# A change to a kernel

A Trainium2 kernel in raw Bass. Each change is traced through the code before it is run; then its result is given, and at the end why.

## The kernel

This version passes the check below. Parts that the changes do not touch are left out, as marked.

~~~python
from contextlib import ExitStack
import numpy as np
import concourse.bass as bass
from concourse import mybir
F32 = mybir.dt.float32
BF16 = mybir.dt.bfloat16
ALU = mybir.AluOpType
ACT = mybir.ActivationFunctionType
AX_X = mybir.AxisListType.X
P = 128
HEADS = 8
HD = P // HEADS
TAPS = 7
EXPERTS = 8
HID = 64
T = 1024
NT = T // P
HALF = 512
TPH = HALF // P
EPS = 1e-5
BIG = 3.0e38
PRE = 512
VPRE = 64
LOW = -1
TERMS = [128, 512, 256, 0, 1, 2, 4, 8, 16, 32, 64, LOW]
NM = len(TERMS)
M_LOW = TERMS.index(LOW)
M_128 = TERMS.index(128)
M_TILES = TERMS.index(512)
M_SHIFT = TERMS.index(1)
SHIFTS = TERMS[M_SHIFT:M_LOW]
# ... lines 32 to 38 stand in the diff
CH = 5
N_DMA = 16
SHIFT_ROWS = 112
N_SHIFT_DMA = 16 * sum(3 if P - off > SHIFT_ROWS else 2 for off in SHIFTS)
N_PSA_FULL, N_PSA_FREE = 16, 14
PSA_V_TOK, PSA_FK_TOK, PSA_SCORES, PSA_SCORES_T, PSA_X, PSA_K, PSA_Q, PSA_V = range(8)
PSA_AHEAD = 2 * 4
N_PRODUCTS = (4, 8, 11)
# ... lines 47 to 53 stand in the diff
N_GATE_STEPS = 24
LAST_BANKS = (0, 1, 2, 3, 0, 1, 2, 0)
LAST_GATE_STEPS = (12, 15, 18, 21)
def upto(b, per_batch, n):
    return b * per_batch + n
def filled(b, use, half):
    return upto(b, N_PSA_FULL, PSA_AHEAD + 2 * use + half + 1)
def psF_bank(u, use):
    return upto(u, N_FRONT + N_HIDDEN, use) % 2
def freed(b, use, half):
    return upto(b, N_PSA_FREE, PSA_AHEAD + 2 * (use - (use > PSA_SCORES_T)) + half + 1)
class Chain:
    def __init__(self, sem, per_batch):
        self.sem, self.per_batch = sem, per_batch
    def start(self, eng, b):
        self.eng, self.b, self.n = eng, b, 0
    def __call__(self, ins):
        self.n += 1
        ins.then_inc(self.sem, 1)
        self.eng.wait_ge(self.sem, upto(self.b, self.per_batch, self.n))
    def done(self):
        assert self.n == self.per_batch, (self.n, self.per_batch)
def block_kernel(nc, x, Wqkv, Wo, conv_w, gate_W, W1, b1, W2, b2, Ws1, bs1, Ws2, bs2, route_scale, out):
    B = x.shape[0]
    x_tok = x.rearrange("b (j p) c -> b p j c", p=P)
    out_tok = out.rearrange("b (j p) c -> b p j c", p=P)
    with ExitStack() as ctx:
# ... lines 81 to 84 left out
        def sem(name):
            return ctx.enter_context(nc.semaphore(name))
        ctx.enter_context(nc.allow_non_contiguous_dma(reason="small bias vectors"))
        ident = sb("ident", [P, P])
# ... lines 89 to 97 left out
        neg_half = sb("neg_half", [P, NT])
        wqkv = sb("wqkv", [P, 3 * P])
        wo = sb("wo", [P, P])
        cw = sb("cw", [P, TAPS])
# ... lines 102 to 107 left out
        x_in = sb("x_in", [P, NT, P])
        x_res = sb("x_res", [P, NT, P])
        xn = sb("xn", [P, NT, P])
        x2 = sb("x2", [P, NT, P])
        xn3 = sb("xn3", [P, NT, P])
        fk_tok = sb("fk_tok", [P, NT, P])
# ... lines 114 to 117 left out
        var1, rstd1, nmr1 = sb("var1", [P, NT]), sb("rstd1", [P, NT]), sb("nmr1", [P, NT])
# ... lines 119 to 128 left out
        xnT = [sb(f"xnT{i}", [P, T]) for i in range(2)]
        kT = sb("kT", [P, PRE + T])
        vT = sb("vT", [P, VPRE + T])
        qT = sb("qT", [P, T])
# ... lines 133 to 136 left out
        prods = sb("prods", [P, 2 * QUADS, T])
        convT = [sb(f"convT{i}", [P, T]) for i in range(2)]
        tapT = [sb(f"tapT{i}", [P, T]) for i in range(3)]
# ... lines 140 to 146 left out
        x3T = sb("x3T", [P, T])
        gate_shared = sb("gate_shared", [P, T])
# ... lines 149 to 153 left out
        hid = sb("hid", [P, CH, T])
        y_out = sb("y_out", [P, NT, P])
        psA = psum("psA", [P, 2, HALF])
        psG = psum("psG", [P, 2, HALF])
        psH = psum("psH", [P, HALF])
        psY = psum("psY", [P, HALF])
        psF = psum("psF", [P, 2, HALF])
        wqkv_ld, conv_ld, wo_ld, ffn_ld = sem("wqkv_ld"), sem("conv_ld"), sem("wo_ld"), sem("ffn_ld")
        x_in_ld, x_res_ld, out_stored = sem("x_in_ld"), sem("x_res_ld"), [sem(f"out_stored{h}") for h in range(2)]
        pool_set, zeros_set, consts_ready = sem("pool_set"), sem("zeros_set"), sem("consts_ready")
        ident_ready = sem("ident_ready")
        w_zeroed, w_means, w_centred = sem("w_zeroed"), sem("w_means"), sem("w_centred")
        stats1 = sem("stats1")
        bn_done = sem("bn_done")
        first_step, first_var = sem("first_step"), sem("first_var")
        first_rstd, first_normed = sem("first_rstd"), sem("first_normed")
        ln1_ready, ln2_ready, ln3_ready, ln4_ready = sem("ln1_ready"), sem("ln2_ready"), sem("ln3_ready"), sem("ln4_ready")
        ln1_step, ln2_step, ln3_step, ln4_step = sem("ln1_step"), sem("ln2_step"), sem("ln3_step"), sem("ln4_step")
        xn_ready = sem("xn_ready")
        psA_full, psA_free, scores_read = sem("psA_full"), sem("psA_free"), sem("scores_read")
        k_feat, q_feat = sem("k_feat"), sem("q_feat")
        fk_ready, fq_ready = sem("fk_ready"), sem("fq_ready")
        kv_summed, kv_ready = sem("kv_summed"), sem("kv_ready")
        prod_ready, group_summed = sem("prod_ready"), sem("group_summed")
        logit_ready, prob_ready, softmax_step = sem("logit_ready"), sem("prob_ready"), sem("softmax_step")
# ... lines 179 to 185 stand in the diff
        hidden_full, hidden_free = sem("hidden_full"), sem("hidden_free")
        gates_turned, shared_ready = sem("gates_turned"), sem("shared_ready")
        gate_spread, gated = sem("gate_spread"), sem("gated")
        gate_step, gT_ready, experts_summed = sem("gate_step"), sem("gT_ready"), sem("experts_summed")
        ss4_ready, out_scaled = sem("ss4_ready"), sem("out_scaled")
# ... lines 191 to 206 stand in the diff
            if u < 2 * B - 1:
                return psF[:, psF_bank(u, use), :]
            return psY[:] if use == C4 else psH[:]
# ... lines 210 to 221 left out
        def output_tile(u, n):
            return (psH if u == 2 * B - 1 and n >= TPH // 2 else outputs(u))[:, bass.ts(n, P)]
        def end_parts(u):
            return [range(0, TPH // 2), range(TPH // 2, TPH)] if u == 2 * B - 1 else [range(TPH)]
        def turned_gates(u):
            return (psG[0:24, 1, :] if u < 2 * B - 1 else psH[0:24, :]).bitcast(BF16)[:, 0:HALF]
# ... lines 228 to 234 stand in the diff
            sp.dma_start(x_res[:], x_tok[0]).then_inc(x_res_ld, 16)
            sp.wait_ge(w_zeroed, 2)
            sp.dma_start(w1[:, 0:EXPERTS * HID].rearrange("d (e h) -> d e h", e=EXPERTS),
                         W1.rearrange("e d h -> d e h")).then_inc(ffn_ld, 16)
            sp.dma_start(w1[:, 4 * P:4 * P + EXPERTS], gate_W).then_inc(ffn_ld, 16)
            sp.dma_start(w1[:, 4 * P + HID:5 * P], Ws1).then_inc(ffn_ld, 16)
            sp.dma_start(w2[:, 0:4, :], W2.rearrange("(c e) h n -> (e h) c n", e=2)).then_inc(ffn_ld, 16)
            for part in range(3):
                sp.dma_start(w2[8 * part:8 * part + 8, 4, :], b2).then_inc(ffn_ld, 16)
            sp.dma_start(w2[24:25, 4, :], bs2.rearrange("(a n) -> a n", a=1)).then_inc(ffn_ld, 16)
            sp.dma_start(w2[HID:P, 4, :], Ws2).then_inc(ffn_ld, 16)
            sp.dma_start(b1c[:], b1.rearrange("(c e) h -> (e h) c", e=2)).then_inc(ffn_ld, 16)
# ... lines 247 to 253 stand in the diff
                sp.dma_start(x_res[:], x_tok[b]).then_inc(x_res_ld, 16)
            def shift_v(b):
                sp.wait_ge(psA_free, freed(b, PSA_V_TOK, 1))
                for n, off in enumerate(SHIFTS):
                    rows = min(SHIFT_ROWS, P - off)
                    sp.dma_start(v_shift[off:off + rows, n], v_tok[0:rows]).then_inc(v_shifted, 16)
                    if off + rows < P:
                        sp.dma_start(v_shift[off + rows:P, n], v_tok[rows:P - off]).then_inc(v_shifted, 16)
                    sp.dma_start(v_shift[0:off, n, 1:NT], v_tok[P - off:P, 0:NT - 1]).then_inc(v_shifted, 16)
            def store(u):
                for part in end_parts(u):
                    sp.wait_ge(out_ready[u % 2], upto(u // 2, TPH, part[-1] + 1))
                    tiles = slice(u % 2 * TPH + part[0], u % 2 * TPH + part[-1] + 1)
                    sp.dma_start(out_tok[u // 2][:, tiles], y_out[:, tiles]).then_inc(out_stored[u % 2], 16)
# ... lines 268 to 283 left out
        def _(pool):
# ... lines 285 to 294 left out
            def constants():
# ... lines 296 to 309 left out
                nc.gpsimd.memset(vT[:, 0:VPRE], 0.0).then_inc(consts_ready, 1)
            def more_constants():
                for m, off in enumerate(TERMS):
# ... lines 313 to 315 left out
                    else:
                        nc.gpsimd.affine_select(out=v, in_=v, compare_op=ALU.is_ge, fill=-BIG, base=-off,
                                                pattern=[[P, NT], [0, HEADS]], channel_multiplier=1)
                for n, off in enumerate(SHIFTS):
# ... lines 320 to 325 stand in the diff
                                            pattern=[[-2, 4], [-1, 2], [0, HID]],
                                            channel_multiplier=1).then_inc(pool_set, 1)
                    pool.wait_ge(pool_set, 4 + part)
                nc.gpsimd.memset(neg_half[0:1, 0:1], -0.5).then_inc(consts_ready, 1)
            def rstd_of(var, src, scale, rstd, step, value, cols):
                nc.gpsimd.tensor_scalar(var[:, cols], src, scale, EPS, ALU.mult, ALU.add).then_inc(step, 1)
                pool.wait_ge(step, value)
                return nc.gpsimd.tensor_tensor(rstd[:, cols], var[:, cols], neg_half[:, cols], ALU.pow)
            def first_rstds():
                for half in range(2):
                    cols = slice(half * TPH, (half + 1) * TPH)
# ... lines 337 to 366 left out
            def ln2(u):
                pool.wait_ge(ss2_ready, u + 1)
                cols = slice(u % 2 * TPH, (u % 2 + 1) * TPH)
                rstd_of(var2, ss2[:, cols], 1.0 / P, rstd2, ln2_step, u + 1, cols).then_inc(ln2_ready, 1)
            def ln3(u):
                pool.wait_ge(ss3_ready, u + 1)
                cols = slice(u % 2 * TPH, (u % 2 + 1) * TPH)
                rstd_of(var3, ss3[:, cols], 1.0 / P, rstd3, ln3_step, upto(u, 2, 1), cols).then_inc(ln3_step, 1)
                pool.wait_ge(ln3_step, upto(u, 2, 2))
                nc.gpsimd.tensor_tensor(nmr3[:, cols], neg_mean[:, u // 2 % 3, cols], rstd3[:, cols],
                                        ALU.mult).then_inc(ln3_ready, 1)
            def ln4(u):
                if u == 2 * B - 1:
                    pool.wait_ge(out_ready[1], upto(B - 1, TPH, 0))
                for i, part in enumerate(end_parts(u)):
                    pool.wait_ge(ss4_ready, u + 1 + i)
                    cols = slice(u % 2 * TPH + part[0], u % 2 * TPH + part[-1] + 1)
                    rstd_of(var4, ss4[:, cols], 1.0 / P, rstd4, ln4_step, u + 1 + i, cols).then_inc(ln4_ready, 1)
            def add_residual(u):
                tiles = slice(0, TPH)
                pool.wait_ge(out_scaled, u // 2 + 1)
                nc.gpsimd.tensor_tensor(y_out[:, tiles, :], y_out[:, tiles, :], x2[:, tiles, :],
                                        ALU.add).then_inc(out_ready[0], TPH)
# ... lines 390 to 395 stand in the diff
                if ffn:
                    ln2(u1)
                if 2 <= b < B:
                    ln4(u0 - 1)
                if attn and b:
# ... lines 401 to 403 left out
                if ffn and attn:
                    ln3(u1)
                if attn and b:
                    sum_taps_third(b)
# ... lines 408 to 413 stand in the diff
                    sum_taps_first(b + 1)
                if attn:
                    ln3(2 * b)
                if not attn:
# ... lines 418 to 422 left out
        def _(act):
            def copy(dst, src):
                return nc.scalar.activation(dst, src, ACT.Copy)
            def evacuate(b, use, half, dst):
# ... lines 427 to 440 stand in the diff
                for half in range(2):
                    evacuate(b - 1, PSA_X, half, xnT[b % 2][:, bass.ts(half, HALF)])
            def evacuate_k(b):
                for half in range(2):
                    evacuate(b - 1, PSA_K, half, kT[:, PRE + half * HALF:PRE + (half + 1) * HALF])
            def evacuate_q(b):
                for half in range(2):
                    evacuate(b - 1, PSA_Q, half, qT[:, bass.ts(half, HALF)])
            def evacuate_v(b):
                for half in range(2):
                    evacuate(b - 1, PSA_V, half, vT[:, VPRE + half * HALF:VPRE + (half + 1) * HALF])
            def scale_taps(b, taps):
                for tap in taps:
# ... lines 454 to 461 stand in the diff
                        act.wait_ge(fk_ready, upto(b, 1, 1))
                    elif tap == 5:
                        act.wait_ge(fq_ready, upto(b, 1, 1))
                    elif tap == 6:
# ... lines 466 to 477 stand in the diff
            def token_major_v(b):
                act.wait_ge(terms_ready, upto(b, NT, 0))
                for half in range(2):
# ... lines 481 to 487 stand in the diff
            def exponentials(b):
                act.wait_ge(logit_ready, upto(b, 1, 1))
                nc.scalar.activation(prob[:], prob[:], ACT.Exp, scale=float(HD) ** -0.5).then_inc(prob_ready, 1)
# ... lines 491 to 494 left out
            def norm2(u):
                act.wait_ge(y_ready, u + 1)
                for n, j in enumerate(unit_tiles(u)):
                    last = nc.scalar.activation(squares[:, j, :], attended(u % 2)[:, bass.ts(n, P)], ACT.Square,
                                                accum_out=ss2[:, j:j + 1])
                last.then_inc(ss2_ready, 1)
            def norm3_squares(u):
                for n, j in enumerate(unit_tiles(u)):
                    act.wait_ge(x2_ready, upto(u, TPH, n + 1))
                    last = nc.scalar.activation(squares[:, j, :], x2_of(u)[:, j, :], ACT.Square,
                                                bias=neg_mean[:, u // 2 % 3, j:j + 1], accum_out=ss3[:, j:j + 1])
                last.then_inc(ss3_ready, 1)
            def normalise3(u):
                act.wait_ge(ln3_ready, u + 1)
                for j in unit_tiles(u):
                    last = nc.scalar.activation(xn3[:, j, :], x2_of(u)[:, j, :], ACT.Identity, bias=nmr3[:, j:j + 1],
                                                scale=rstd3[:, j:j + 1])
# ... lines 512 to 523 left out
            def hidden(u, chunks):
                if u == 0:
                    act.wait_ge(ffn_ld, N_FFN_LD)
                for c in chunks:
                    act.wait_ge(hidden_full, upto(u, N_HIDDEN, c + 1))
                    nc.scalar.activation(hid[:, c, half_cols(u)], hidden_bank(u, c), ACT.Gelu,
                                         bias=b1c[:, c:c + 1]).then_inc(hidden_free, 1)
            def shared_hidden(u):
                nc.scalar.activation(hid[HID:P, 4, half_cols(u)], gate_shared[HID:P, half_cols(u)], ACT.Gelu,
                                     bias=bs1c[HID:P, :]).then_inc(shared_ready, 1)
# ... lines 534 to 539 left out
            def norm4(u):
# ... lines 541 to 543 left out
                for i, part in enumerate(end_parts(u)):
                    act.wait_ge(experts_summed, u + 1 + i)
                    for n in part:
                        j = unit_tiles(u)[n]
                        last = nc.scalar.activation(kept[:, n, :], output_tile(u, n), ACT.Square,
                                                    accum_out=ss4[:, j:j + 1])
                    last.then_inc(ss4_ready, 1)
            def scale_outputs(u):
                if u >= 2:
                    act.wait_ge(out_stored[0], upto(u // 2, N_DMA, 0))
                act.wait_ge(ln4_ready, u + 1)
                for j in range(TPH):
# ... lines 556 to 575 stand in the diff
                        gate_logits(u0)
                    if b:
                        scale_taps(b, range(5, TAPS))
                    if ffn:
                        norm3_squares(u1)
                        hidden(u0, range(0, 2))
# ... lines 582 to 589 stand in the diff
                        shared_hidden(u0)
                        gates_expert_major(u0)
                        gate_rows(u0)
                        evacuate_x3(u1)
# ... lines 594 to 599 stand in the diff
                    if ffn:
                        hidden(u1, range(0, 2))
                    if ffn:
                        norm4(u0)
                    if more:
# ... lines 605 to 607 left out
                    if ffn:
                        hidden(u1, range(2, 4))
                        shared_hidden(u1)
# ... lines 611 to 617 stand in the diff
                        nc.scalar.activation(table_load[:], neg_half[:, 0:1], ACT.Exp)
                        norm2(2 * b + 1)
                        normalise3(2 * b)
                    if more:
                        evacuate_v(b + 1)
# ... lines 623 to 651 left out
        def _(dve):
            nc.vector.memset(w1[:, 4 * P:5 * P], 0.0).then_inc(w_zeroed, 1)
            nc.vector.memset(w2[:, 4, :], 0.0).then_inc(w_zeroed, 1)
            nc.vector.memset(hid[0:32, 4, :], 1.0)
# ... lines 656 to 664 stand in the diff
                        last = nc.vector.bn_stats(bn[:, j, :], x_in[:, j, :])
                    first_chain(last)
                    for j in tiles:
                        last = nc.vector.bn_aggr(mv[:, j, :], bn[:, j, :])
                    first_chain(last)
                    nc.vector.tensor_scalar(var1[:, cols], mv[:, cols, 1], EPS, None, ALU.add).then_inc(first_var, 1)
                for half in range(2):
                    cols = slice(half * TPH, (half + 1) * TPH)
                    dve.wait_ge(first_rstd, half + 1)
# ... lines 674 to 685 stand in the diff
                dve.wait_ge(bn_done, upto(b - 1, 1, 1))
                for j in range(NT):
                    last = nc.vector.bn_aggr(mv[:, j, :], bn[:, j, :])
                last.then_inc(stats1, 1)
            def centre_weights():
                dve.wait_ge(consts_ready, 1)
                nc.vector.tensor_copy(identb[:], ident[:])
                dve.wait_ge(wo_ld, 16)
                nc.vector.tensor_reduce(row_mean[:, 0:1], wo[:], AX_X, ALU.add)
                dve.wait_ge(ffn_ld, N_FFN_LD)
                nc.vector.tensor_reduce(row_mean[:, 1:1 + CH], w2[:], AX_X, ALU.add).then_inc(w_means, 1)
                dve.wait_ge(w_means, 1)
                nc.vector.tensor_scalar(row_mean[:], row_mean[:], 1.0 / P, None, ALU.mult).then_inc(w_means, 1)
                dve.wait_ge(w_means, 2)
                nc.vector.tensor_scalar(wo[:], wo[:], row_mean[:, 0:1], None, ALU.subtract)
                nc.vector.tensor_tensor(w2[:], w2[:], row_mean[:, 1:1 + CH].unsqueeze(2).to_broadcast([P, CH, P]),
                                        ALU.subtract).then_inc(w_centred, 1)
            def key_features(b):
                dve.wait_ge(k_feat, upto(b, 1, 1))
                nc.vector.scalar_tensor_tensor(out=fkT[:], in0=kexp[:], scalar=1.0, in1=fkT[:], op0=ALU.min,
                                               op1=ALU.add, accum_out=ksum[:]).then_inc(fk_ready, 1)
            def query_features(b):
                dve.wait_ge(q_feat, upto(b, 1, 1))
# ... lines 709 to 723 stand in the diff
                nc.vector.tensor_scalar(ksum_sel[:, 16:16 + HEADS], head_sel[:], ksum[:], None, ALU.mult)
                beside(0)
                dve.wait_ge(kv_summed, upto(b, 1, 1))
                nc.vector.tensor_tensor(kv[:], psY[:, 0:P], head_mask[:], ALU.mult).then_inc(kv_ready, 1)
                beside(1)
            def softmax_logits(b):
                dve.wait_ge(psA_full, filled(b, PSA_SCORES_T, 1))
# ... lines 731 to 753 left out
            def weigh_low(b):
                dve.wait_ge(low_ready, upto(b, 1, 1))
                for half, src in enumerate((psH, psY)):
                    tiles = slice(half * TPH, (half + 1) * TPH)
# ... lines 758 to 762 left out
            def weigh(b, j, beside):
# ... lines 764 to 768 left out
                def term(m0, m1, src):
                    w = prob[:, j, m0:m1, :].unsqueeze(3).to_broadcast([P, m1 - m0, HEADS, HD])
                    dst = terms[:, j % TERM_BUFS, m0:m1, :].rearrange("p m (h d) -> p m h d", d=HD)
# ... lines 772 to 778 left out
                    term(M_128, M_128 + 1, v_tok[:, j - 1:j, :])
# ... lines 780 to 801 stand in the diff
                b, half = u // 2, u % 2
                dve.wait_ge(x_res_ld, upto(b, N_DMA, 16))
# ... lines 804 to 806 left out
                for j in range(half * TPH, (half + 1) * TPH):
                    nc.vector.scalar_tensor_tensor(out=x2_of(u)[:, j, :], in0=attended(half)[:, bass.ts(j % TPH, P)],
                                                   scalar=rstd2[:, j:j + 1],
                                                   in1=x_res[:, j, :], op0=ALU.mult, op1=ALU.add).then_inc(x2_ready, 1)
                    beside(j % TPH)
            def gates(u, steps):
# ... lines 813 to 815 left out
                tt, ts, red = nc.vector.tensor_tensor, nc.vector.tensor_scalar, nc.vector.tensor_reduce
                rec, copy = nc.vector.reciprocal, nc.vector.tensor_copy
# ... lines 818 to 876 left out
            def gate_hidden(u, chunks):
                cols = bass.ts(u % 2, HALF)
# ... lines 879 to 884 left out
            def finish(u):
                if u >= 2:
                    dve.wait_ge(out_stored[u % 2], upto(u // 2, N_DMA, 0))
                for i, part in enumerate(end_parts(u)):
                    dve.wait_ge(ln4_ready, u + 1 + i)
                    for n in part:
                        j = u % 2 * TPH + n
                        nc.vector.scalar_tensor_tensor(out=y_out[:, j, :], in0=output_tile(u, n), scalar=rstd4[:, j:j + 1],
                                                       in1=x2_of(u)[:, j, :], op0=ALU.mult,
                                                       op1=ALU.add).then_inc(out_ready[u % 2], 1)
            first_norm()
            dve.wait_ge(consts_ready, 1)
            dve.wait_ge(zeros_set, 1)
            for b in range(B + 1):
                attn, ffn, more = b < B, b >= 1, b < B - 1
                u0, u1 = 2 * b - 2, 2 * b - 1
# ... lines 901 to 914 stand in the diff
                            gates(u, (first + n,))
                    return beside
                if attn and not more:
                    products(b, 2)
                if attn and b >= 2:
# ... lines 920 to 922 left out
                if more:
                    products(b, 2, gate_step_of(u0, 0))
# ... lines 925 to 938 stand in the diff
                    weigh_low(b)
# ... lines 940 to 966 left out
        def _(pe):
            def claim_psA(b, use, half):
# ... lines 969 to 986 stand in the diff
                for half in range(2):
                    claim_psA(b, use, half)
# ... lines 989 to 996 stand in the diff
                project(b - 1, PSA_Q, 0)
            def project_v(b):
                project(b - 1, PSA_V, 2)
            def token_major_v(b):
                turn(b, PSA_V_TOK, lambda j: vT[:, VPRE + j * P:VPRE + (j + 1) * P])
            def token_major_fk(b):
                pe.wait_ge(fk_ready, upto(b, 1, 1))
                turn(b, PSA_FK_TOK, lambda j: fkT[:, bass.ts(j, P)])
            def linear_state(b, first):
                if not first:
                    pe.wait_ge(x2_ready, upto(b, NT, -TPH))
                pe.wait_ge(psA_free, freed(b, PSA_FK_TOK, 1))
                for j in range(NT):
                    ins = pe.matmul(psY[:, 0:P], fk_tok[:, j, :], v_tok[:, j, :], start=(j == 0), stop=(j == NT - 1))
# ... lines 1011 to 1016 stand in the diff
                for half in range(2):
                    if s == 0:
                        claim_psA(b, PSA_SCORES, half)
                    cols = bass.ts(half, HALF)
                    for q in range(QUADS):
                        off = TERMS[SLOTS * q + s]
                        none = off == 512 and half == 0
                        if none:
                            continue
                        low = off == LOW
                        ins = pe.matmul(psA[32 * q:32 * q + 32, half, :], ksum_sel[:] if low else slot_sel[:, s, :],
                                        fqT[:, cols] if low else prods[:, QUADS * (s % 2) + q, cols],
                                        start=(s == 0), stop=(s == 2))
                    if s == 2:
                        ins.then_inc(psA_full, 1)
                if s < 2:
                    ins.then_inc(group_summed, 1)
            def turn_scores(b):
                turn(b, PSA_SCORES_T, lambda j: scoresT[:, bass.ts(j, P)])
            def low(b):
# ... lines 1037 to 1039 left out
                for j in range(NT):
                    dst = (psY if j // TPH else psH)[:, bass.ts(j % TPH, P)]
# ... lines 1042 to 1111 left out
            def gates_expert_major(u):
# ... lines 1113 to 1115 left out
                dst = turned_gates(u)
                for n in range(TPH):
                    ins = pe.transpose(dst[:, bass.ts(n, P)], gparts[:, n].rearrange("p a e -> p (a e)"), identb[:])
# ... lines 1119 to 1124 stand in the diff
                        pe.wait_ge(gT_ready, u + 1)
                    if c >= 2 or u == 2 * B - 1:
                        pe.wait_ge(gated, upto(u, 4, c - 1))
                    pe.matmul(psG[:, c % 2, :], gate_sel[:, c, :], gT[:, u % 2, :], start=True, stop=True).then_inc(gate_spread, 1)
            def experts_out(u, tiles=range(TPH)):
# ... lines 1130 to 1144 left out
            def keep_busy(n, bank=psH):
                for k in range(n):
                    pe.transpose(bank[:, bass.ts(k % TPH, P)], ident[:], ident[:])
            pe.wait_ge(ident_ready, 1)
# ... lines 1149 to 1176 stand in the diff
                    turn_scores(b)
                    if ffn:
# ... lines 1179 to 1192 left out
                    if more:
                        project_k(b + 1)
                    if ffn:
                        hidden(u1, range(0, 2))
                    if b == 0:
# ... lines 1198 to 1203 stand in the diff
                                hidden(u1, range(2, 4))
                            if j == 4:
# ... lines 1206 to 1270 left out
~~~

## The check

Each version is built for the chip and then run in the instruction-level simulator with its race detector on. The run must end, and the outputs must be finite and agree with the reference within bounds. A version can fail by a data race, a semaphore race, a deadlock, NaN or inf, wrong values, a read of memory that it has not written, or a refusal by the build. The simulator fills memory that was never written with NaN and refuses most reads of bytes that still belong to an earlier tile.

## Change 1, to the kernel above

~~~diff
--- before.py
+++ after.py
@@ -32,7 +32,9 @@
 NV = M_LOW
 SLOTS, QUADS = 3, 4
 TERM_BUFS = 4
-WARM_UP = 28
+WARM_UP = 20
+FIRST_FILL_SUM, FIRST_FILL_TERMS = 20, 24
+POOL_PRODUCTS = ((0, 3), (1, 3), (2, 2))
 FILL_SUM = 12
 FILL_FRONT = 5
 FILL_X3, FILL_C4, FILL_LOGITS = 10, 4, 8
@@ -47,7 +49,6 @@
 N_SOFTMAX_STEPS = 5
 N_FIRST_STEPS = 4
 N_SUMS, N_SIDE = 4, 2
-N_CONV_STEPS = TAPS
 N_FRONT = 3
 N_HIDDEN = 4
 X3, C4, LOGITS = range(N_FRONT)
@@ -179,7 +180,8 @@
         v_shifted, low_ready, low_used = sem("v_shifted"), sem("low_ready"), sem("low_used")
         terms_ready, terms_summed = sem("terms_ready"), sem("terms_summed")
         tap_scaled, sums_added, side_added = sem("tap_scaled"), sem("sums_added"), sem("side_added")
-        conv_step = sem("conv_step")
+        first_ld, first_xn = [sem(f"first_ld{h}") for h in range(2)], [sem(f"first_xn{h}") for h in range(2)]
+        first_turned, first_products, first_taps, first_added = sem("first_turned"), sem("first_products"), sem("first_taps"), sem("first_added")
         hT_ready, y_ready = sem("hT_ready"), sem("y_ready")
         ss2_ready, x2_ready, ss3_ready, xn3_ready = sem("ss2_ready"), sem("x2_ready"), sem("ss3_ready"), sem("xn3_ready")
         front_full, front_free = sem("front_full"), sem("front_free")
@@ -191,16 +193,21 @@
         out_ready = [sem(f"out_ready{h}") for h in range(2)]
         softmax_chain = Chain(softmax_step, N_SOFTMAX_STEPS)
         first_chain = Chain(first_step, N_FIRST_STEPS)
-        conv_chain = Chain(conv_step, N_CONV_STEPS)
         def bank(tile):
             return tile // TPH, bass.ts(tile % TPH, P)
+        def first_bank(use, half):
+            return {PSA_K: psA, PSA_Q: psF, PSA_V: psG, PSA_FK_TOK: psF}[use][:, half, :]
+        def first_count(use, half):
+            return 7 + half if use == PSA_V else 3 + 2 * half + (use == PSA_Q)
+        def first_tap(tap):
+            return (convT[0][:], tapT[0][:], tapT[1][:], tapT[2][:], gate_shared[:], x3T[:], hid[:, 0, :])[tap]
         def tap_home(b, tap):
             return (convT[b % 2], tapT[0], tapT[1], tapT[2], kexp, qexp, tapT[0])[tap][:]
-        def product(eng, s, q):
+        def product(eng, s, q, t0=0, t1=T):
             off = TERMS[SLOTS * q + s]
-            t0 = HALF if off == 512 else 0
-            return eng.tensor_tensor(prods[:, QUADS * (s % 2) + q, t0:T], qT[:, t0:T],
-                                     kT[:, PRE - off + t0:PRE - off + T], ALU.mult)
+            t0 = max(t0, HALF if off == 512 else 0)
+            return eng.tensor_tensor(prods[:, QUADS * (s % 2) + q, t0:t1], qT[:, t0:t1],
+                                     kT[:, PRE - off + t0:PRE - off + t1], ALU.mult)
         def x2_of(u):
             return x2[:] if u < 2 * B - 2 else qexp[:].rearrange("p (j c) -> p j c", c=P)
         def front(u, use):
@@ -228,7 +235,9 @@
         block = ctx.enter_context(nc.Block())
         @block.sync
         def _(sp):
-            sp.dma_start(x_in[:], x_tok[0]).then_inc(x_in_ld, 16)
+            for half in range(2):
+                tiles = slice(half * TPH, (half + 1) * TPH)
+                sp.dma_start(x_in[:, tiles], x_tok[0][:, tiles]).then_inc(first_ld[half], 16)
             sp.dma_start(wqkv[:], Wqkv).then_inc(wqkv_ld, 16)
             sp.dma_start(cw[:], conv_w).then_inc(conv_ld, 16)
             sp.dma_start(wo[:], Wo).then_inc(wo_ld, 16)
@@ -247,7 +256,11 @@
             sp.dma_start(bs1c[HID:P, :], bs1.rearrange("(h a) -> h a", a=1)).then_inc(ffn_ld, 16)
             sp.dma_start(rscale[:], route_scale.rearrange("(a n) -> a n", a=1).to_broadcast([P, 1])).then_inc(ffn_ld, 16)
             def load_next(b):
-                sp.wait_ge(xn_ready, upto(b, NT, NT))
+                if b:
+                    sp.wait_ge(xn_ready, upto(b - 1, NT, NT))
+                else:
+                    sp.wait_ge(first_xn[0], 1)
+                    sp.wait_ge(first_xn[1], 1)
                 sp.dma_start(x_in[:], x_tok[b + 1]).then_inc(x_in_ld, 16)
             def load_residual(b):
                 sp.wait_ge(x2_ready, upto(b, NT, 0))
@@ -320,6 +333,23 @@
                     nc.gpsimd.memset(v_shift[0:off, n, 0, :], 0.0)
                 for e in range(EXPERTS):
                     nc.gpsimd.memset(first_pref[:, :, e:e + 1], float(EXPERTS - e))
+                nc.gpsimd.memset(neg_half[0:1, 0:1], -0.5).then_inc(consts_ready, 1)
+            def first_pool_products():
+                pool.wait_ge(consts_ready, 2)
+                pool.wait_ge(psA_free, freed(-1, PSA_Q, 1))
+                for s, q in POOL_PRODUCTS:
+                    if s == 2:
+                        pool.wait_ge(group_summed, 1)
+                    product(nc.gpsimd, s, q).then_inc(first_products, 1)
+            def first_conv(half):
+                cols = bass.ts(half, HALF)
+                for tap in range(1, TAPS):
+                    pool.wait_ge(first_taps, tap + 1)
+                    if tap > 1:
+                        pool.wait_ge(first_added, (TAPS - 1) * half + tap - 1)
+                    nc.gpsimd.tensor_tensor(convT[0][:, cols], convT[0][:, cols], first_tap(tap)[:, cols],
+                                            ALU.add).then_inc(first_added, 1)
+            def gate_constants():
                 for part in range(3):
                     v = gate_sel[:].rearrange("r c (a n) -> r c a n", a=2)
                     nc.gpsimd.affine_select(out=v, in_=v, compare_op=ALU.not_equal, fill=1.0, base=-EXPERTS * part,
@@ -390,6 +420,8 @@
             first_rstds()
             constants()
             more_constants()
+            first_pool_products()
+            gate_constants()
             for b in range(B + 1):
                 attn, ffn, more = b < B, b >= 1, b < B - 1
                 u0, u1 = 2 * b - 2, 2 * b - 1
@@ -408,6 +440,9 @@
                 if ffn and attn:
                     ln4(u0)
                     add_residual(u0)
+                if b == 0:
+                    first_conv(0)
+                    first_conv(1)
                 if attn:
                     ln2(2 * b)
                 if more:
@@ -427,14 +462,34 @@
                 act.wait_ge(psA_full, filled(b, use, half))
                 copy(dst, psA[:, half, :]).then_inc(psA_free, 1)
             def normalise1(b, tiles=range(NT)):
-                if b:
-                    act.wait_ge(ln1_ready, upto(b - 1, 1, 1))
-                    act.wait_ge(psA_free, freed(b - 2, PSA_X, 1))
+                act.wait_ge(ln1_ready, upto(b - 1, 1, 1))
+                act.wait_ge(psA_free, freed(b - 2, PSA_X, 1))
                 for j in tiles:
-                    if b == 0 and j % TPH == 0:
-                        act.wait_ge(first_normed, j // TPH + 1)
                     nc.scalar.activation(xn[:, j, :], x_in[:, j, :], ACT.Identity, bias=nmr1[:, j:j + 1],
                                          scale=rstd1[:, j:j + 1]).then_inc(xn_ready, 1)
+            def first_normalise():
+                act.wait_ge(first_normed, 1)
+                for j in range(TPH):
+                    last = nc.scalar.activation(xn[:, j, :], x_in[:, j, :], ACT.Identity, bias=nmr1[:, j:j + 1],
+                                                scale=rstd1[:, j:j + 1])
+                last.then_inc(first_xn[0], 1)
+            def first_evacuate(use, half, dst):
+                act.wait_ge(psA_full, first_count(use, half))
+                copy(dst, first_bank(use, half)).then_inc(psA_free, 3 if (use, half) == (PSA_K, 0) else 1)
+            def first_evacuations():
+                for half in range(2):
+                    first_evacuate(PSA_K, half, kT[:, PRE + half * HALF:PRE + (half + 1) * HALF])
+                    first_evacuate(PSA_Q, half, qT[:, bass.ts(half, HALF)])
+                for half in range(2):
+                    first_evacuate(PSA_V, half, vT[:, VPRE + half * HALF:VPRE + (half + 1) * HALF])
+            def scale_first_taps(taps):
+                for tap in taps:
+                    if tap == 0:
+                        act.wait_ge(psA_free, freed(-1, PSA_V, 1))
+                        act.wait_ge(conv_ld, 16)
+                        act.wait_ge(consts_ready, 1)
+                    nc.scalar.activation(first_tap(tap), vT[:, VPRE - tap:VPRE - tap + T], ACT.Copy,
+                                         scale=cw[:, TAPS - 1 - tap:TAPS - tap]).then_inc(first_taps, 1)
             def evacuate_x(b):
                 if b >= 2:
                     act.wait_ge(y_ready, upto(b - 1, 2, 0))
@@ -454,8 +509,7 @@
                     if tap == 0:
                         act.wait_ge(psA_free, freed(b - 1, PSA_V, 1))
                         if b == 1:
-                            act.wait_ge(conv_ld, 16)
-                            act.wait_ge(consts_ready, 1)
+                            act.wait_ge(first_added, 2 * (TAPS - 1))
                         else:
                             act.wait_ge(hT_ready, upto(b - 1, 2, 0))
                     elif tap == 4:
@@ -466,12 +520,13 @@
                         act.wait_ge(sums_added, N_DMA * upto(b - 1, N_SUMS, 1))
                     nc.scalar.activation(tap_home(b, tap), vT[:, VPRE - tap:VPRE - tap + T], ACT.Copy,
                                          scale=cw[:, TAPS - 1 - tap:TAPS - tap]).then_inc(tap_scaled, 1)
-            def features(b):
+            def key_parts(b):
                 act.wait_ge(psA_free, freed(b - 1, PSA_Q, 1))
                 if b >= 2:
                     act.wait_ge(sums_added, N_DMA * upto(b - 1, N_SUMS, 0))
                 nc.scalar.activation(kexp[:], kT[:, PRE:PRE + T], ACT.Exp)
                 nc.scalar.activation(fkT[:], kT[:, PRE:PRE + T], ACT.Relu).then_inc(k_feat, 1)
+            def query_parts(b):
                 nc.scalar.activation(qexp[:], qT[:], ACT.Exp)
                 act.wait_ge(low_used, b)
                 nc.scalar.activation(fqT[:], qT[:], ACT.Relu).then_inc(q_feat, 1)
@@ -481,7 +536,9 @@
                     evacuate(b, PSA_V_TOK, half, v_tok[:, half * TPH:(half + 1) * TPH, :].rearrange("p j c -> p (j c)"))
             def token_major_fk(b):
                 for half in range(2):
-                    evacuate(b, PSA_FK_TOK, half, fk_tok[:, half * TPH:(half + 1) * TPH, :].rearrange("p j c -> p (j c)"))
+                    act.wait_ge(psA_full, filled(b, PSA_FK_TOK, half))
+                    copy(fk_tok[:, half * TPH:(half + 1) * TPH, :].rearrange("p j c -> p (j c)"),
+                         psA[:, half, :] if b else first_bank(PSA_FK_TOK, half)).then_inc(psA_free, 1)
             def scores(b):
                 for half in range(2):
                     evacuate(b, PSA_SCORES, half, scoresT[:, bass.ts(half, HALF)])
@@ -556,20 +613,17 @@
                     last = nc.scalar.activation(y_out[:, j, :], outputs(u)[:, bass.ts(j, P)], ACT.Copy,
                                                 scale=rstd4[:, j:j + 1])
                 last.then_inc(out_scaled, 1)
-            normalise1(0)
-            act.wait_ge(psA_free, freed(-1, PSA_X, 1))
-            evacuate_k(0)
-            evacuate_q(0)
-            features(0)
-            evacuate_v(0)
+            first_normalise()
+            first_evacuations()
+            key_parts(0)
+            token_major_v(0)
+            query_parts(0)
+            token_major_fk(0)
+            scale_first_taps(range(0, 4))
             for b in range(B + 1):
                 attn, ffn, more = b < B, b >= 1, b < B - 1
                 u0, u1 = 2 * b - 2, 2 * b - 1
                 if attn:
-                    if b == 0:
-                        token_major_v(b)
-                    if b == 0:
-                        token_major_fk(b)
                     if ffn:
                         evacuate_x3(u0)
                     if ffn:
@@ -582,8 +636,10 @@
                     if more and b:
                         normalise1(b + 1, range(0, TPH))
                     scores(b)
-                    if more:
-                        normalise1(b + 1, range(TPH if b else 0, NT))
+                    if b == 0:
+                        scale_first_taps(range(4, TAPS))
+                    if more and b:
+                        normalise1(b + 1, range(TPH, NT))
                     if ffn:
                         normalise3(u1)
                         hidden(u0, range(2, 4))
@@ -594,6 +650,8 @@
                     exponentials(b)
                     if ffn:
                         gate_logits(u1)
+                    if b == 0:
+                        normalise1(b + 1)
                     if more:
                         evacuate_x(b + 1)
                         evacuate_k(b + 1)
@@ -611,7 +669,8 @@
                         gates_expert_major(u1)
                         gate_rows(u1)
                     if more:
-                        features(b + 1)
+                        key_parts(b + 1)
+                        query_parts(b + 1)
                     norm2(2 * b)
                     if not more:
                         norm3_squares(2 * b)
@@ -656,9 +715,9 @@
             nc.vector.memset(hid[32:HID, 4, :], 0.0)
             nc.vector.memset(ksum_sel[:], 0.0).then_inc(zeros_set, 1)
             def first_norm():
-                dve.wait_ge(x_in_ld, N_DMA)
                 first_chain.start(dve, 0)
                 for half in range(2):
+                    dve.wait_ge(first_ld[half], N_DMA)
                     tiles = range(half * TPH, (half + 1) * TPH)
                     cols = slice(half * TPH, (half + 1) * TPH)
                     for j in tiles:
@@ -674,12 +733,17 @@
                     nc.vector.scalar_tensor_tensor(out=nmr1[:, cols], in0=mv[:, cols, 0], scalar=-1.0,
                                                    in1=rstd1[:, cols], op0=ALU.mult,
                                                    op1=ALU.mult).then_inc(first_normed, 1)
+                dve.wait_ge(first_normed, 2)
+                for j in range(TPH, NT):
+                    last = nc.vector.tensor_scalar(xn[:, j, :], x_in[:, j, :], rstd1[:, j:j + 1], nmr1[:, j:j + 1],
+                                                   ALU.mult, ALU.add)
+                last.then_inc(first_xn[1], 1)
                 nc.vector.tensor_scalar(neg_mean[:, 0, :], mv[:, :, 0], -1.0, None, ALU.mult)
                 for half in range(2):
                     dve.wait_ge(psA_full, filled(-1, PSA_X, half))
-                    nc.vector.tensor_copy(xnT[0][:, bass.ts(half, HALF)], psA[:, half, :]).then_inc(psA_free, 1)
+                    nc.vector.tensor_copy(xnT[0][:, bass.ts(half, HALF)], psA[:, half, :]).then_inc(first_turned, 1)
             def stats(b):
-                dve.wait_ge(x_in_ld, upto(b, N_DMA, N_DMA))
+                dve.wait_ge(x_in_ld, upto(b, N_DMA, 0))
                 for j in range(NT):
                     last = nc.vector.bn_stats(bn[:, j, :], x_in[:, j, :])
                 last.then_inc(bn_done, 1)
@@ -709,15 +773,21 @@
                 nc.vector.scalar_tensor_tensor(out=fqT[:], in0=qexp[:], scalar=1.0, in1=fqT[:], op0=ALU.min,
                                                op1=ALU.add).then_inc(fq_ready, 1)
             def products(b, s, beside=lambda n: None):
-                if s == 0:
+                if s == 0 and b:
                     dve.wait_ge(psA_free, freed(b - 1, PSA_Q, 1))
                 if s == 1:
                     dve.wait_ge(y_ready, upto(b, 2, 0))
                 if s == 2:
                     dve.wait_ge(group_summed, upto(b, 2, 1))
-                mine = [q for q in range(QUADS) if TERMS[SLOTS * q + s] != LOW]
+                mine = [q for q in range(QUADS) if TERMS[SLOTS * q + s] != LOW and (b or (s, q) not in POOL_PRODUCTS)]
+                if b == 0 and s == 0:
+                    dve.wait_ge(psA_free, first_count(PSA_Q, 0))
+                    for q in mine:
+                        product(nc.vector, s, q, 0, HALF)
+                    dve.wait_ge(psA_free, first_count(PSA_Q, 1))
                 for n, q in enumerate(mine):
-                    product(nc.vector, s, q).then_inc(prod_ready, 1)
+                    ins = product(nc.vector, s, q, HALF if b == 0 and s == 0 else 0, T)
+                    ins.then_inc(prod_ready, 2 if b == 0 and q == mine[-1] else 1)
                     beside(n)
             def linear_state(b, beside):
                 dve.wait_ge(fk_ready, upto(b, 1, 1))
@@ -780,22 +850,12 @@
                 beside(1)
                 term(M_SHIFT, M_LOW, v_shift[:, :, j, :]).then_inc(terms_ready, 1)
                 beside(2)
-            def first_conv(shifts):
-                if 0 in shifts:
-                    dve.wait_ge(psA_free, freed(-1, PSA_V, 1))
-                    dve.wait_ge(conv_ld, N_DMA)
-                    conv_chain.start(dve, 0)
-                for shift in shifts:
-                    v, w = vT[:, VPRE - shift:VPRE - shift + T], cw[:, TAPS - 1 - shift:TAPS - shift]
-                    if shift == 0:
-                        conv_chain(nc.vector.tensor_scalar(convT[0][:], v, w, None, ALU.mult))
-                    else:
-                        conv_chain(nc.vector.scalar_tensor_tensor(out=convT[0][:], in0=v, scalar=w, in1=convT[0][:],
-                                                                  op0=ALU.mult, op1=ALU.add))
             def add_conv(b, half):
                 dve.wait_ge(terms_summed, upto(b, NT, TPH * (half + 1)))
                 if b:
                     dve.wait_ge(sums_added, N_DMA * upto(b - 1, N_SUMS, N_SUMS))
+                else:
+                    dve.wait_ge(first_added, (TAPS - 1) * (half + 1))
                 cols = bass.ts(half, HALF)
                 nc.vector.tensor_tensor(hT[:, cols], psH[:], convT[b % 2][:, cols], ALU.add).then_inc(hT_ready, 1)
             def residual(u, beside=lambda n: None):
@@ -901,14 +961,13 @@
                 if attn:
                     products(b, 0)
                     if b == 0:
+                        products(b, 1)
                         key_features(0)
                     query_features(b)
-                    if more:
+                    if more and b:
                         stats(b + 1)
-                if b == 0:
-                    centre_weights()
-                if attn:
-                    products(b, 1)
+                    if b:
+                        products(b, 1)
                 def gate_step_of(u, first):
                     def beside(n):
                         if attn and ffn:
@@ -925,14 +984,12 @@
                 if attn:
                     linear_state(b, gate_step_of(u0, 3 if more else 0))
                     if b == 0:
+                        stats(b + 1)
+                        centre_weights()
                         dve.wait_ge(consts_ready, 2)
                     if ffn:
                         gates(u0, range(5 if more else 2, 24))
-                    if b == 0:
-                        first_conv(range(0, 4))
                     softmax_logits(b)
-                    if b == 0:
-                        first_conv(range(4, TAPS))
                     if ffn:
                         gate_hidden(u0, range(0, 4))
                     softmax_weights(b)
@@ -969,18 +1026,24 @@
                 if use == PSA_X:
                     if b >= 0:
                         pe.wait_ge(scores_read, upto(b, 2, half + 1))
+                elif use == PSA_SCORES and b == 0:
+                    pe.wait_ge(psA_free, freed(b, PSA_V_TOK, half))
                 elif use == PSA_V_TOK:
                     pe.wait_ge(psA_free, freed(b - 1, PSA_V, half))
                 else:
                     pe.wait_ge(psA_free, freed(b, use - 1, half))
-            def turn(b, use, src, later_half=None):
+            def turn(b, use, src):
                 for j in range(NT):
                     h, cols = bank(j)
-                    if j == TPH and later_half:
-                        pe.wait_ge(*later_half)
-                    if j % TPH == 0:
-                        claim_psA(b, use, h)
-                    ins = pe.transpose(psA[:, h, cols], src(j), ident[:])
+                    if j % TPH == 0 and use == PSA_X and b < 0:
+                        pe.wait_ge(first_xn[h], 1)
+                    if b == 0 and use == PSA_FK_TOK:
+                        dst = first_bank(use, h)
+                    else:
+                        dst = psA[:, h, :]
+                        if j % TPH == 0:
+                            claim_psA(b, use, h)
+                    ins = pe.transpose(dst[:, cols], src(j), ident[:])
                     if j % TPH == TPH - 1:
                         ins.then_inc(psA_full, 1)
             def project(b, use, part):
@@ -989,8 +1052,20 @@
                     pe.matmul(psA[:, half, :], wqkv[:, bass.ts(part, P)], xnT[(b + 1) % 2][:, bass.ts(half, HALF)],
                               start=True, stop=True).then_inc(psA_full, 1)
             def turn_x(b):
-                pe.wait_ge(xn_ready, upto(b, NT, TPH if b == 0 else NT))
-                turn(b - 1, PSA_X, lambda j: xn[:, j, :], later_half=(xn_ready, NT) if b == 0 else None)
+                if b:
+                    pe.wait_ge(xn_ready, upto(b - 1, NT, NT))
+                turn(b - 1, PSA_X, lambda j: xn[:, j, :])
+            def first_projection(use, part, half):
+                ins = pe.matmul(first_bank(use, half), wqkv[:, bass.ts(part, P)], xnT[0][:, bass.ts(half, HALF)],
+                                start=True, stop=True)
+                ins.then_inc(psA_full, 1)
+            def first_projections():
+                for half in range(2):
+                    pe.wait_ge(first_turned, half + 1)
+                    first_projection(PSA_K, 1, half)
+                    first_projection(PSA_Q, 0, half)
+                for half in range(2):
+                    first_projection(PSA_V, 2, half)
             def project_k(b):
                 project(b - 1, PSA_K, 1)
             def project_q(b):
@@ -1011,6 +1086,8 @@
                 ins.then_inc(kv_summed, 1)
             def sum_heads(b, s):
                 pe.wait_ge(prod_ready, upto(b, N_PRODUCTS[2], N_PRODUCTS[s]))
+                if b == 0:
+                    pe.wait_ge(first_products, s + 1)
                 if s == 2:
                     pe.wait_ge(fq_ready, upto(b, 1, 1))
                     pe.wait_ge(kv_ready, upto(b, 1, 1))
@@ -1119,6 +1196,8 @@
                 ins.then_inc(gates_turned, 1)
             def spread_gates(u, chunks):
                 for c in chunks:
+                    if c == 0 and u == 0:
+                        pe.wait_ge(consts_ready, 3)
                     if c == 0 and u % 2 == 0 and 0 < u < 2 * B - 2:
                         pe.wait_ge(out_ready[1], upto(u // 2, TPH, 0))
                     if c < 2:
@@ -1149,28 +1228,29 @@
             keep_busy(WARM_UP, psG[:, 0, :])
             pe.wait_ge(wqkv_ld, 16)
             turn_x(0)
-            project_k(0)
-            project_q(0)
-            project_v(0)
+            first_projections()
             for b in range(B + 1):
                 attn, ffn, more = b < B, b >= 1, b < B - 1
                 u0, u1 = 2 * b - 2, 2 * b - 1
                 if attn:
                     if b == 0:
                         token_major_v(b)
-                        token_major_fk(b)
                         pe.wait_ge(consts_ready, 1)
                     sum_heads(b, 0)
+                    if b == 0:
+                        token_major_fk(b)
+                        sum_heads(b, 1)
                     if ffn:
                         turn_x3(u0)
                         gate_logits(u0)
                     linear_state(b, b == 0)
                     if ffn:
                         turn_logits(u0)
-                    sum_heads(b, 1)
+                    if b:
+                        sum_heads(b, 1)
                     if ffn:
                         hidden(u0, range(0, 2))
-                    keep_busy(FILL_SUM, psG[:, 1, :])
+                    keep_busy(FILL_SUM if b else FIRST_FILL_SUM, psG[:, 1, :])
                     sum_heads(b, 2)
                     if ffn:
                         hidden(u0, (2,))
@@ -1198,6 +1278,8 @@
                         project_q(b + 1)
                     if ffn:
                         experts_out(u0)
+                    if b == 0:
+                        keep_busy(FIRST_FILL_TERMS, psG[:, 1, :])
                     for j in range(NT):
                         if ffn:
                             if j == 2:
~~~

### Trace

1. Hunks in order.
- Constants: WARM_UP 20, two fill counts, POOL_PRODUCTS; N_CONV_STEPS goes.
- Semaphores: conv_step goes; first_ld, first_xn, first_turned, first_products, first_taps and first_added come.
- Helpers: first_bank (psA, psF, psG), first_count, first_tap (convT[0], tapT, gate_shared, x3T, hid[:,0,:]), and product with t0/t1.
- SP: x is loaded in halves; load_next waits change.
- Pool: three products, first_conv, split constants with a third consts_ready.
- ACT: first_normalise, first_evacuations, scaled taps, features split, fk from psF, reordered b=0.
- DVE: half-wise loads, xn half 1, first_turned, reduced products, stats and centre_weights moved, first_conv removed.
- PE: new claims and turns, K/Q/V per half into separate banks, fk before sum_heads(0,1), fills.

2. psA_full at the start. filled(-1,PSA_X,half) is -16+8+8+half+1 = 1, 2. PE then issues K0, Q0, K1, Q1, V0, V1, giving 3 to 8. first_count gives K 3/5, Q 4/6, V 7/8, which match. V_TOK gives 9, 10; fk 11, 12; scores 13, 14; turned scores 15, 16. sum_heads(0,1) adds only to group_summed, so its new place does not shift psA_full.

3. psA_free. The x copies now increment first_turned, so two units are missing. `3 if (use, half) == (PSA_K, 0) else 1` restores them: K0 3, Q0 4, K1 5, Q1 6, V 7 and 8. freed(-1,PSA_Q,1) = -14+8+10+1+1 = 6 and freed(-1,PSA_V,1) = 8. All these increments come from ACT, in queue order; the tokens then give 9/10, fk 11/12, scores 13/14. No printed wait uses the skipped values 1 or 2 except normalise1(1), at which ACT has already passed psA_full 8.

4. Do banks collide at the start? K0 overwrites psA half 0 after `pe.wait_ge(first_turned, half + 1)`; DVE may then be reading psA half 1, another bank. Q uses psF and V uses psG; each half is one bank. Warm-up writes psG half 0 from PE itself. token_major_v claims with psA_free 7 and 8, so K has left psA and vT is written.

5. fk turns into psF without a claim. Can Q still be there? PE has already waited for psA_free 8, which includes both Q copies. The next fronts into psF occur at b=1, after linear_state's wait for psA_free 12, the fk copies. Filling psG half 1 also follows the wait for 8.

6. Scores claim: b=0 waits for freed(0,PSA_V_TOK,half) = 9, 10. psA then holds open sums from s=0 to s=2, and fk no longer touches it. The Trainium skill's PSUM page says that a start flag clears bits over the bank and quadrant written; the quads use different quadrants, and the intervening transposes use psF and psG, so no partial sum loses its bits.

7. x input. first_ld[h] reaches 16 per half and DVE waits on each before bn_stats. ACT normalises tiles 0-3 after first_normed 1. DVE waits for first_normed 2 before using rstd1 and nmr1 as scalars for tiles 4-7. PE waits on first_xn[h] at j=0 and j=4. load_next(0) waits for both, so x_in is not overwritten under a reader.

8. Are later counts right? The first x_in_ld increment is now batch 1: upto(1,16,0) = 16, batch 2 gives 32. xn_ready gets 8 per batch from batch 1; turn_x(1) and load_next(1) wait for 8, turn_x(2) for 16. Hidden users of either semaphore cannot be checked.

9. DVE products. s=0 owns offsets 128, 0, 4; s=1 owns 512, 1, 8; s=2 owns 256, 2. Increments are 1+1+2 = 4, then 8, then 1+2 = 11, equal to N_PRODUCTS. The early half reads kT up to PRE+512-off and qT to 512 after psA_free 4 (K0 and Q0). The second half waits for 6. Offset 512 keeps t0 = 512.

10. Pool products take offsets 32, 64 and 16 after psA_free 6 and its own consts_ready 2. PE waits for first_products 1, 2, 3. The third product writes slot 2, used by s=0: `pool.wait_ge(group_summed, 1)` orders it behind the PE read. Both operands are SBUF, legal for Pool. evacuate_k(1) and evacuate_q(1) need PE work behind sum_heads(0,2), so kT and qT survive long enough. The lines that zero kT's pad are left out.

11. Constants. consts_ready 2 now precedes gate_sel. Its printed reader, spread_gates, adds a wait for 3 at u=0, c=0. The pool_set waits keep their order. The repeated memset writes the same -0.5 to one neg_half element; the printed ACT table_load reader comes at the last attention batch, behind later Pool results such as ln3_ready. Hidden early readers stay unknown.

12. Convolution. ACT waits for psA_free 8, conv_ld and consts_ready 1, then writes seven separate buffers. Pool tap 1 waits for first_taps 2, tap 6 for 7; half 1 tap 2 waits for first_added 7. add_conv waits for 6 and 12. Pool increments follow its FIFO, and completion needs all eight cores, so a later add cannot stand in for tap 6 of half 0.

13. Are the borrowed buffers overwritten early? x3T, gate_shared and hid chunk 0 are written at unit 0 only in half 0, downstream of hT half 0 and first_added 6; unit 1 is downstream of 12. scale_taps(1) waits for first_added 12 before reusing tapT. The former DVE reads of vT are gone; ACT's own tap reads are ordered before evacuate_v(1) through first_taps, first_added, hT_ready and the psA_full of project_v(1).

14. Startup order for a cycle: ACT key_parts feeds k_feat, token_major_v needs only PE, query_parts feeds q_feat. DVE runs products 0 and 1, then key_features, so fk_ready comes. PE does sum_heads(0,0), fk, sum_heads(0,1), linear_state. DVE's products(0,2) needs group_summed 1, already reachable. No wait points back.

15. Later in b=0: stats(1) needs only the DMA released by first_xn. centre_weights needs loads; its wo and w2 uses come after. ACT scales taps 4-6 after scores, then exponentials, then normalise1(1). PE's turn_x(1) needs scores_read, which the DVE logits supply. Pool first_conv stands before ln2(0), so add_conv, norm2 and ln2 do not form a cycle. The Pool place of ln1(1) is left out. For B=1 the waits of the unguarded stats(1) and normalise1(1) would have no producer; B is not printed, and the batch-pipelined code points to B above 1.

16. The printed counts and orders close. The riskiest new access is the unclaimed fk transpose into psF, closed by PE's earlier wait for freed(-1,PSA_V,half) up to 8. Residual risk is a hidden wait on xn_ready or a hidden neg_half reader. The forecast is a pass.

Verdict before the run: it passes the check (chance of passing: 77 in 100).

### Result

The version passed the check. It also gave the right result on a Trainium2 chip.

## Why change 1 passed

A near version failed with a data race:

~~~text
RaceCondition: Single-core race (core 0)
READ(kT) without proper synchronization with prior op WRITE(kT) which is Pool instruction #23, but this READ is only synchronized with Pool instructions through #19.
Prior Instruction I-206 :  PL Memset out=[dt.float32@kT_set:[[1536, 128], [1, 512]]] mode=Const constant=0 
Current Instruction I-259 :  PL TensorTensor wait:S[psA_free]>=6 out=[dt.float32@prods_set+3072:[[8192, 128], [1, 1024]]] in=[dt.float32@qT_set:[[1024, 128], [1, 1024]], dt.float32@kT_set+480:[[1536, 128], [1, 1024]]] op=AluOpType.mult  update:S[first_products]++1
~~~

From that version to this one:

~~~diff
--- before.py
+++ after.py
@@ -336,4 +336,5 @@
                 nc.gpsimd.memset(neg_half[0:1, 0:1], -0.5).then_inc(consts_ready, 1)
             def first_pool_products():
+                pool.wait_ge(consts_ready, 2)
                 pool.wait_ge(psA_free, freed(-1, PSA_Q, 1))
                 for s, q in POOL_PRODUCTS:
~~~

The easiest break is in `first_pool_products`. `product` for (0, 3) uses offset 32, so Pool reads kT from column 512 - 32 = 480. Columns 480 to 511 are the zero pad, written by Pool's memset of columns 0 to 511.

`pool.wait_ge(psA_free, freed(-1, PSA_Q, 1))` waits for 6. That proves the K and Q copies by ACT, but not the pad. `pool.wait_ge(consts_ready, 2)` covers it: the second increment sits on the `neg_half` memset that ends `more_constants`, behind the pad memset on Pool. The third comes later, in `gate_constants`, and cannot fill the count.

The near version lacks only that wait. Its message names I-206, the kT memset (Pool #23), and I-259, the product reading `kT_set+480`, synchronized only through #19. The deciding rule comes from the message: Pool program order alone is not accepted, and a Pool instruction reading an earlier Pool write needs a completion wait or an explicit drain.

The Trainium skill's GPSIMD page states the stale read for partitions that a different core wrote. Here both operands span 128 partitions with no partition offset, so each core reads its own share. The message is therefore stricter than the page's case. The near version on a chip: not run.

The trace in hindsight. The forecast was right. Step 10 decided it: it recorded "its own consts_ready 2" before the products, but never tied that wait to the pad, saying the zeroing lines are left out; step 16 then ranked psF as riskiest. Recounted: psA_free 6 and 8, psA_full 3 to 8, product counts 4, 8, 11 and first_added 6 and 12 all hold. Steps 8, 11, 13 and 15 leaned partly on left-out lines. The pass settles for this check the doubts about hidden xn_ready waits, early neg_half readers, and the unguarded `stats(1)` at the B tested; B = 1 is not run.

To carry over. When work moves to Pool, list every range each operand covers, pads included, and find a completion wait for each writer, or for Pool itself a wait or an explicit drain; here the wait on ACT's copies did not cover the pad Pool cleared.
